# A change to a kernel

A Trainium2 kernel in raw Bass. Each change is traced through the code before it is run; then its result is given, and at the end why.

## The inputs

From the reference program:

~~~python
kernel_name = 'mk_flamingo_gated_d2_seqx_r8_c0b0f7'
~~~

The reference program's inputs, by name, type and shape:

~~~text
x: float32 [64, 64, 256]
ctx_512: float32 [64, 64, 64]
g_xattn: float32 [2]
g_ffn: float32 [2]
L0_ffn_gate_w: float32 [64, 256]
L0_ffn_gu_w: float32 [64, 128, 256]
L0_ffn_dp_w: float32 [64, 256, 64]
L0_ffn_sh_gate_w: float32 [64, 256]
L0_ffn_sh_up_w: float32 [64, 256]
L0_ffn_sh_down_w: float32 [256, 64]
L0_ffn_sh_gate1_w: float32 [1, 256]
L1_xattn_Wc: float32 [256, 256]
L1_xattn_bc: float32 [256]
L1_ffn_w_fc: float32 [1024, 256]
L1_ffn_w_proj: float32 [256, 1024]
~~~

## The kernel

This version passes the check below. Parts that the changes do not touch are left out, as marked.

~~~python
import numpy as np
import concourse.bass as bass
from concourse import mybir
ALU = mybir.AluOpType
ACT = mybir.ActivationFunctionType
AX = mybir.AxisListType
F32 = mybir.dt.float32
F16 = mybir.dt.float16
BF16 = mybir.dt.bfloat16
I32 = mybir.dt.int32
RMAX = bass.bass_isa.ReduceOp.max
P = 128
B, S, H = 64, 64, 256
C = 64
NT = B * S // P
G = 4
E, I = 64, 64
NPAIR = E // 2
CH = 512
NCH = B * S // CH
TPC = CH // P
KT = H // P
# ... lines 23 to 38 left out
LNB = 8
NYA = 8
# ... lines 41 to 46 left out
FLOOR = 1.5 * 2.0 ** 14
SHORT_GRID = 17.0
# ... lines 49 to 54 stand in the diff
    at, out = 0, {}
    for name, width in (("ident", P), ("ones0", 4 * 8), ("ones1", 2 * 4)):
# ... lines 57 to 59 left out
def attention_table():
# ... lines 61 to 66 left out
    put("ident", np.eye(P))
    for layer, (nk, d) in enumerate(LAYERS):
        pair = np.arange(nk // 2)[None, :, None]
# ... lines 70 to 121 left out
def known(t):
    return isinstance(t, int)
def stand_alone(eng, side):
    eng.sem_inc(side, 1)
def inside(t):
    return not known(t) or 0 <= t < NT
def past(t, n):
    return not known(t) or t >= n
# ... lines 130 to 142 left out
def tiles(eng, n, body, tail=0):
    body(0, 0)
    body(1, 1)
    with eng.Fori(2, n - tail - 1, 2) as t:
        body(t, 0)
        body(t + 1, 1)
    for t in range(n - tail, n):
        body(t, t % 2)
def flamingo_block(nc, x_in, ctx, ctxT, gates, consts, wpairs, wsmall, wshdown, wc_in, bc_in, wfc_in, wproj_in, out):
    sb = lambda name, shape, dt=F32: nc.alloc_sbuf_tensor(name, shape, dt)
    sem = nc.alloc_semaphore
    cols, CW = const_columns()
    x = sb("x", [P, NT, H])
    cst = sb("cst", [P, CW])
    region = sb("region", [P, EX1 * EW], F16)
    RW = region[:, :].rearrange("p (e w) -> p e w", w=EW)
    V = sb("V", [P, B, C])
    KH = sb("KH", [P, B, S], F16)
    KL = sb("KL", [P, B, S], F16)
    gate = sb("gate", [P, 4])
    tg = sb("tg", [P, 4])
    neghalf = sb("neghalf", [P, 1])
    epsilon = sb("epsilon", [P, 1])
    idx = sb("idx", [P, NT, 8], I32)
# ... lines 167 to 173 stand in the diff
    used = [0]
    def carve(shape, dt=F32):
        n = int(np.prod(shape))
        size = 4 if dt in (F32, I32) else 2
        a = used[0]
        used[0] += -(-n * size // 64) * 16
        assert used[0] <= arena_bytes // 4, used[0] * 4
        v = arena[:, a:a + -(-n * size // 4)]
        if dt != F32:
            v = v.bitcast(dt)
        if len(shape) == 2:
            v = v.rearrange("p (a b) -> p a b", b=shape[1])
        if len(shape) == 3:
            v = v.rearrange("p (a b c) -> p a b c", b=shape[1], c=shape[2])
        if len(shape) == 4:
            v = v.rearrange("p (a b c d) -> p a b c d", b=shape[1], c=shape[2], d=shape[3])
        return v
    W0 = C + 8
    XG = [carve([G, C + W0]) for _ in range(2)]
# ... lines 193 to 203 left out
    stage = [(carve([2 * KT, 2, I]), carve([2, H])) for _ in range(2)]
    used[0] = ont_at
    ONT = [carve([KT, P]) for _ in range(2)]
    XD = [carve([H]) for _ in range(2)]
# ... lines 208 to 215 left out
    XN = [carve([H]) for _ in range(2)]
    kept = V[:, :, :].rearrange("p b c -> p (b c)")
# ... lines 218 to 224 stand in the diff
    nv, su, ri, th, sg = ([carve([1]) for _ in range(2)] for _ in range(5))
    MR, EXL, WU, WD = ([carve([E]) for _ in range(2)] for _ in range(4))
# ... lines 227 to 234 left out
    shared = carve([H])
# ... lines 236 to 248 left out
    YS = [carve([GT, H]) for _ in range(2)]
    xs = [nc.dram_tensor(f"xs{h}", (XROWS, XW), F16, kind="Internal").ap() for h in range(NHALF)]
    ys = [nc.dram_tensor(f"ys{h}", (YROWS, H), F32, kind="Internal").ap() for h in range(NHALF)]
    used[0] = 0
    R, HS = ([carve([CH]) for _ in range(4)] for _ in range(2))
# ... lines 254 to 267 stand in the diff
    WF8 = hb[:, 8192:8192 + KT * FF].rearrange("p (k f) -> p k f", k=KT)
    WP8 = hb[:, 10240:10240 + NF * H].rearrange("p (f h) -> p f h", f=NF)
    H8 = [hb[:, 12288 + 4096 * n:12288 + 4096 * (n + 1)].rearrange("p (f t) -> p f t", f=NF) for n in range(2)]
    bank8 = nc.alloc_psum_tensor("bank", [P, 8 * 512], F32)
    bank = [bank8[:, n * 512:(n + 1) * 512] for n in range(8)]
# ... lines 273 to 275 left out
    ident = cv("ident")
# ... lines 277 to 287 left out
    d_small, d_late, d_w, d_route = (sem(n) for n in ("d_small", "d_late", "d_w", "d_route"))
    d_stage = [sem(f"d_stage{n}") for n in range(2)]
    d_xr = [sem(f"d_xr{i}") for i in range(4)]
    d_ya = [sem(f"d_ya{i}") for i in range(NYA)]
    sent = [sem(f"sent{i}") for i in range(2)]
    d_fill = sem("d_fill")
    d_ys = [sem(f"d_ys{i}") for i in range(2)]
    d_x, d_kt, d_ctx = ([sem(f"{n}{part}") for part in range(parts)] for n, parts in (("d_x", 3), ("d_kt", 2), ("d_ctx", 2)))
    FIRST = ((0, 8), (8, B))
    PIECES = (FIRST[0],) + tuple((8 + 14 * n, 22 + 14 * n) for n in range(4))
    d_wf = sem("d_wf")
# ... lines 299 to 313 stand in the diff
    LNS = [LNA, LNA, LNA, LND]
    xv = x_in.rearrange("(n p) h -> p n h", p=P)
    ov = out.rearrange("(n p) h -> p n h", p=P)
    def gu_view(t, at):
        return RW[:, bass.ds(2 * t, 2), at:at + KT * P].rearrange("p e (m i) -> p e m i", i=I)
    def tile_x(t):
        return x[:, bass.ds(t, 1), :].rearrange("p a h -> p (a h)") if not known(t) else x[:, t, :]
    def attention_shape(layer):
        nk, d = LAYERS[layer]
        return nk, d, nk // 2, C + nk, G * nk * S // 512, nk // 4
    rnames = ("hi", "lo", "tp", "xt", "lg", "top", "ex", "inner", "place", "whi", "rk", "small", "split", "base", "gu", "sth", "sih", "sih2", "sdn",
              "xadd", "cn", "table", "est")
    R_ = {n: sem("r_" + n) for n in rnames}
# ... lines 327 to 334 left out
    def place_at(step, t):
        return len(PLACE) * t + PLACE.index(step) + 1
# ... lines 337 to 343 stand in the diff
    with nc.Block() as block:
        def masks(layer):
# ... lines 346 to 349 left out
        def _(sp):
# ... lines 351 to 353 left out
            for n, g in enumerate(gates):
                sp.dma_start(gate[:, 2 * n:2 * n + 2], g.rearrange("(a d) -> a d", a=1).to_broadcast([P, 2])).then_inc(d_small, 16)
            def keys(part):
                b0, b1 = FIRST[part]
                for half in range(2):
                    sp.dma_start(KF[half * C:(half + 1) * C, b0 * S:b1 * S], ctxT[:, b0 * S:b1 * S]).then_inc(d_kt[part], 16)
            def values(part):
                b0, b1 = FIRST[part]
                for half in range(2):
                    sp.dma_start(V[half * S:(half + 1) * S, b0:b1, :], ctx[b0:b1].rearrange("b t c -> t b c")).then_inc(d_ctx[part], 16)
            keys(0)
            values(0)
            def pair(n, dst, done):
                sp.dma_start(dst[0].rearrange("p m e i -> p (m e i)"), wpairs[:, bass.ds(n, 1), 0:KT * 2 * P].rearrange("p a w -> p (a w)")).then_inc(done, 16)
                for e in range(2):
                    for half in range(2):
                        sp.dma_start(dst[1][half * I:(half + 1) * I, e, :], wpairs[e * I:(e + 1) * I, bass.ds(n, 1), KT * 2 * P:PW].rearrange("p a w -> p (a w)")).then_inc(done, 16)
# ... lines 371 to 376 left out
            sp.wait_ge(half_set, 3)
# ... lines 378 to 410 left out
            def fetch(g):
                v = rows(g)
                for q in range(TQ):
                    if g >= 2:
                        sp.wait_ge(R_["tp"], NT + (g - 2) * TQ + q + 1)
                    sp.dma_start(RAW[g % 2][q], xs[g // NG][bass.ds(v[q], P), :]).then_inc(d_xr[g % 4], 16)
                if g >= 4:
                    sp.wait_ge(M["gu"], (g - 3) * GT)
                sp.dma_start_transpose(XTD[g % 4], xs[g // NG][bass.ds(v[TQ], P), :]).then_inc(d_xr[g % 4], 16)
# ... lines 420 to 440 left out
                sp.wait_ge(d_ys[i], 16 * NGG // 2)
            sp.dma_start(KM[:, 0:2 * 4 * S].bitcast(F32), masks(1)).then_inc(d_late, 16)
# ... lines 443 to 449 stand in the diff
                    stand_alone(sp, side_s)
                    sp.dma_start(ov[:, bass.ds(c * TPC + 2 * i, 2), :], YO[i].rearrange("p (a h) -> p a h", h=H)).then_inc(stored[i], 16)
            for i in range(2):
                sp.wait_ge(stored[i], 16 * NCH)
        @block.gpsimd
        def _(pool):
            pool.memset(neghalf[:, :], -0.5).then_inc(half_set, 1)
            pool.memset(epsilon[:, :], EPS).then_inc(half_set, 1)
            pool.memset(ZERO, 0.0).then_inc(half_set, 1)
# ... lines 459 to 470 stand in the diff
                if layer == 0:
                    pool.wait_ge(d_small, 16 * 4)
# ... lines 473 to 478 stand in the diff
                for j in range(2):
                    for b in range(2):
# ... lines 481 to 493 stand in the diff
                        pool.wait_ge(wlo_done, 2 * t + 1)
                        stand_alone(pool, side_v)
                        pool.tensor_tensor(RW[I:P, bass.ds(2 * t, 2), KT * P:SW], stage[j][1][I:P],
                                           RW[I:P, bass.ds(2 * t, 2), KT * P:SW], ALU.subtract).then_inc(wlo_done, 1)
                        pool.wait_ge(wlo_done, 2 * t + 2)
                        stand_alone(pool, side_v)
# ... lines 500 to 514 stand in the diff
                    pool.wait_ge(d_ya[t % NYA], 16 * (8 * (t // NYA) + k))
                pool.indirect_dma_start(tile_x(t), None, ys[t // HT], bass.IndirectOffsetOnAxis(ap=idx[:, t, k:k + 1], axis=0),
                                        compute_op=ALU.add).then_inc(d_ya[t % NYA], 16)
# ... lines 518 to 528 stand in the diff
                    if n >= 2:
                        pool.wait_ge(sent[n % 2], 16 * (n // 2))
                    pool.indirect_dma_start(xs[t // HT], bass.IndirectOffsetOnAxis(ap=at_row[:, t, n % 8:n % 8 + 1], axis=0), ROW[t % NROW], None).then_inc(sent[n % 2], 16)
# ... lines 532 to 534 left out
                gather(0, n)
# ... lines 536 to 559 stand in the diff
                act.activation(CW8[n % 2], src, ACT.Abs, scale=FS[:, 18 + n // 2:19 + n // 2]).then_inc(F["wabs"], 1)
            act.wait_ge(d_small, 16 * 4)
            act.activation(tg[:, :], gate[:, :], ACT.Tanh).then_inc(tanh_done, 1)
# ... lines 563 to 567 left out
            def attention(layer, a):
                nk, d, npair, w, nmx, nsc = attention_shape(layer)
                def blocks(v, half):
                    at = v[half * S:(half + 1) * S, 0, half * d:(half + 1) * d]
                    return bass.AP(at.tensor, at.offset, [list(at.ap[0]), [4 * W0, 2], [w + 2 * d, npair], [1, d]])
                act.wait_ge(a["vd_set"], 6)
                if layer == 1:
                    act.wait_ge(d_ctx[0], 32 + 8 * 32)
                def exps(t, j, u):
# ... lines 577 to 581 left out
                    act.activation(EX[(u + (0 if nsc == 2 else 2 * j)) % 4], bank[4 + u % 2][:, :], ACT.Exp,
                                   scale=d ** -0.5).then_inc(a["ex_ready"], 1)
# ... lines 584 to 688 left out
            for g in range(NGG + 1):
# ... lines 690 to 702 left out
                if g >= 1:
# ... lines 704 to 707 left out
                        act.wait_ge(d_ys[i % 2], 16 * (i // 2))
# ... lines 709 to 725 stand in the diff
                    n = c * NF + f
                    act.wait_ge(F["r_ready"], n + 1)
                    if past(c, 1) or f >= 4:
                        act.wait_ge(F["hu_done"], n - 3)
                    act.activation(HS[f % 4], R[f % 4], ACT.Square).then_inc(F["hs_ready"], 1)
                for f in range(NF):
                    if past(c, 1) or f >= 4:
                        act.wait_ge(F["hs_ready"], c * NF + f - 3)
                    act.wait_ge(F["h_ready"], NCH * NF // FGRP + c * NF + f + 1)
                    act.activation(R[f % 4], bank[f % 4][:, :], ACT.Relu, scale=FS[:, 22:23]).then_inc(F["r_ready"], 1)
# ... lines 736 to 738 left out
            tiles(act, NCH, squares)
        @block.vector
        def _(dve):
            def low_keys(n):
                b0, b1 = PIECES[n]
                dve.wait_ge(kt_hi, n + 1)
                dve.tensor_tensor(KL[0:C, b0:b1, :].rearrange("p b t -> p (b t)"), KF[0:C, b0 * S:b1 * S],
                                  KH[0:C, b0:b1, :].rearrange("p b t -> p (b t)"), ALU.subtract).then_inc(kv_ready, 1)
            def stats(t, j, layer):
                n, l = STAT_BASE[layer] + t + 1, LNS[layer]
                dve.bn_stats(st[:, j, :], tile_x(t)).then_inc(l["stats"], 1)
# ... lines 750 to 761 stand in the diff
                if s == 0:
                    dve.wait_ge(d_wf, 32)
                    biggest(FS[:, 1:2], WF, F["wam"])
# ... lines 765 to 775 stand in the diff
                dve.tensor_scalar(cc, cc, FLOOR, None, ALU.max).then_inc(F[kind + "c_done"], 1)
                dve.wait_ge(F[kind + "c_done"], n + 1)
                dve.scalar_tensor_tensor(uu, src, inv, cc, ALU.mult, ALU.add).then_inc(F[kind + "u_done"], 1)
            def weight_rounding(n):
                part = slice((n % 2) * 2 * CH, (n % 2 + 1) * 2 * CH)
                src = (WF, WP)[n // 2][:, part]
                dst = (WF8, WP8)[n // 2].rearrange("p k f -> p (k f)")[:, part]
                quantise(src, FS[:, 12 + n // 2:13 + n // 2], CW8[n % 2], UW8[n % 2], n, "w")
                dve.wait_ge(F["wu_done"], n + 1)
                dve.tensor_tensor(dst, UW8[n % 2], CW8[n % 2], ALU.subtract).then_inc(F["w8_ready"], 1)
            def attention(layer, a):
                nk, d, npair, w, nmx, nsc = attention_shape(layer)
                gpu = G // nmx
                ln = 0 if layer == 0 else 2
                if layer == 0:
                    low_keys(0)
                    dve.wait_ge(tanh_done, 1)
# ... lines 793 to 800 stand in the diff
                                      keys[:, bass.ds(t * 2, 2), :].unsqueeze(2).to_broadcast([P, 2, nk, S]),
                                      m.unsqueeze(1).to_broadcast([P, 2, nk, S]), ALU.mult).then_inc(done, 1)
                def heads(ap):
                    return ap.rearrange("p (k g d) -> p g k d", g=G, d=d)
                def maxima(t, j, u):
                    n = t * nmx + u + 1
                    dve.wait_ge(a["mx_ready"], n)
                    dve.tensor_reduce(XG[j][:, u * gpu:(u + 1) * gpu, 2 * C:C + w],
                                      bank[2 + u % 2][:, :].rearrange("p (g k t) -> p g k t", g=gpu, t=S),
                                      AX.X, ALU.max).then_inc(a["mx_done"], 1)
                def step(t, j):
# ... lines 812 to 814 left out
                    if inside(t - 1):
                        o = bank[7][:, 0:G * w].rearrange("p (g w) -> p g w", g=G)
                        dve.wait_ge(a["ot_ready"], t)
                        dve.reciprocal(RC[:, :, 0:nk], o[:, :, C:w]).then_inc(a["rc_done"], 1)
# ... lines 819 to 821 left out
                    if inside(t - 1):
                        dve.wait_ge(a["rc_done"], t)
                        if layer == 1 and past(t, 3):
                            dve.wait_ge(a["ont_ready"], t - 2)
                        dve.tensor_tensor(heads(ON[1 - j]), o[:, :, 0:C].rearrange("p g (k d) -> p g k d", d=d),
                                          RC[:, :, 0:nk].unsqueeze(3).to_broadcast([P, G, nk, d]), ALU.mult).then_inc(a["on_ready"], 1)
                    if inside(t + 2):
                        if past(t, 0):
                            dve.wait_ge(a["sc_ready"], (t + 1) * 2 * nsc)
                        if layer == 0 and known(t) and t in (-2, 2, 3):
# ... lines 832 to 847 stand in the diff
                        dve.wait_ge(a["on_ready"], t)
                        dve.scalar_tensor_tensor(tile_x(t - 1), ON[1 - j], tg[:, 0:1], tile_x(t - 1), ALU.mult, ALU.add).then_inc(a["x_done"], 1)
                    if inside(t + 2):
# ... lines 851 to 877 stand in the diff
                            weight_scales((0, 1, 3)[t + 3])
                        elif t < 4:
# ... lines 880 to 886 left out
            dve.tensor_tensor(small_l[:, :, 0:E], smf[:, :, 0:E], small_h[:, :, 0:E], ALU.subtract).then_inc(R_["small"], 1)
            dve.tensor_tensor(small_l[:, :, E:E + 1], smf[:, :, E + 2 * I:E + 2 * I + 1], small_h[:, :, E:E + 1], ALU.subtract).then_inc(R_["small"], 1)
            dve.wait_ge(R_["split"], 2)
            dve.tensor_tensor(RW[:, E, SW:EW].rearrange("p (k w) -> p k w", k=KT), smf[:, :, E:E + 2 * I],
                              RW[:, E, 0:KT * P].rearrange("p (k w) -> p k w", k=KT), ALU.subtract).then_inc(R_["split"], 1)
            dve.tensor_tensor(RW[I:P, E, KT * P:SW], shared[I:P], RW[I:P, E, KT * P:SW], ALU.subtract).then_inc(R_["split"], 1)
            def normalise(t):
# ... lines 894 to 896 left out
                dve.wait_ge(l["rs"], STAT_BASE[1] + t + 1)
                dve.tensor_scalar(XN[t % 2], tile_x(t), mvr[:, t, 0:1], rsr[:, t, :], ALU.subtract, ALU.mult).then_inc(l["out"], 1)
            def low(t):
                dve.wait_ge(R_["hi"], t + 1)
                dve.tensor_tensor(ROW[t % NROW][:, H:2 * H], XN[t % 2], ROW[t % NROW][:, 0:H], ALU.subtract).then_inc(R_["lo"], 1)
            def shared_inner(t):
                dve.wait_ge(R_["sth"], t + 1)
                dve.scalar_tensor_tensor(SGU[0:I], STH[0:I], 1.0, bank[6][0:I, 0:P], ALU.add, ALU.mult).then_inc(R_["inner"], 1)
# ... lines 905 to 907 left out
                dve.tensor_tensor(SIN[0:I], bank[6][I:P, 0:P], SGU[0:I], ALU.mult).then_inc(R_["inner"], 1)
# ... lines 909 to 970 left out
                dve.bn_stats(st[:, t % 4, :], tile_x(t)).then_inc(l["stats"], 1)
# ... lines 972 to 1034 left out
            for g in range(NGG + 1):
# ... lines 1036 to 1038 left out
                if g < NGG:
# ... lines 1040 to 1048 left out
                    dve.tensor_tensor(IN[j], gub[j][I:P, :], SL[j], ALU.mult).then_inc(M["in"], 1)
                if g >= 1:
# ... lines 1051 to 1055 left out
                    dve.tensor_tensor(YS[i % 2][:, 0:2, :], yb[0], WS[i % 2][:, 0:2].unsqueeze(2).to_broadcast([P, 2, H]), ALU.mult).then_inc(M["ye"], 1)
                if g < NGG:
# ... lines 1058 to 1060 left out
                    dve.tensor_copy(IH[j][I:P], IH[j][0:I]).then_inc(M["ih2"], 1)
                    dve.tensor_tensor(IL[j][0:I], IN[j].rearrange("p (q t) -> p q t", q=GT), IH[j][0:I], ALU.subtract).then_inc(M["il"], 1)
# ... lines 1063 to 1110 stand in the diff
                    dve.wait_ge(F["hs_ready"], n + 1)
                    dve.tensor_scalar(CC[f % 4], HS[f % 4], SHORT_GRID, SHORT_FLOOR, ALU.mult, ALU.max).then_inc(F["hc_done"], 1)
                    dve.wait_ge(F["hc_done"], n + 1)
                    dve.tensor_tensor(UU[f % 4], CC[f % 4], HS[f % 4], ALU.subtract).then_inc(F["hu_done"], 1)
                    if f == 0 and past(c, 2):
                        dve.wait_ge(F["y_ready"], (c - 1) * 2)
                    dve.wait_ge(F["hu_done"], n + 1)
                    dve.tensor_tensor(H8[j][:, f, :], CC[f % 4], UU[f % 4], ALU.subtract).then_inc(F["h8_ready"], 1)
                if past(c, 1):
                    finish(c - 1, 1 - j)
            def finish(c, j):
                for i in range(2):
                    dve.wait_ge(F["y_ready"], 2 * c + i + 1)
                    if past(c, 1):
                        dve.wait_ge(stored[i], 16 * c)
                    dve.scalar_tensor_tensor(YO[i], bank[4 + 2 * j + i][:, :], FS[:, 23:24],
                                             x[:, bass.ds(c * TPC + 2 * i, 2), :].rearrange("p a h -> p (a h)"),
                                             ALU.mult, ALU.add).then_inc(F["y_done"], 1)
# ... lines 1129 to 1131 left out
        def _(pe):
            def attention(layer, a):
# ... lines 1134 to 1137 left out
                ln = STAT_BASE[0 if layer == 0 else 2]
                def maxima(t, j, u):
                    n = t * nmx + u
                    if past(t, 1) or u >= 2:
                        pe.wait_ge(a["mx_done"], n - 1)
# ... lines 1143 to 1171 left out
                def step(t, j):
# ... lines 1173 to 1198 left out
                    if inside(t + 2):
                        pe.wait_ge(LNA["out"], ln + t + 3)
                        if past(t, -1):
                            pe.wait_ge(a["q_ready"], t + 2)
                        if layer == 1 and past(t, 4):
                            pe.wait_ge(F["xf_ready"], t - 3)
# ... lines 1205 to 1207 left out
                        mm.then_inc(a["t1_ready"], 1)
                    if inside(t):
                        values(t, j, 0)
                    if inside(t + 1):
                        pe.wait_ge(a["mx_done"], (t + 2) * nmx)
                        if past(t, 0):
                            pe.wait_ge(a["q2_ready"], t + 1)
                        if layer == 1 and past(t, 2):
                            pe.wait_ge(a["x_done"], t - 1)
                        for g in range(G):
                            mm = pe.transpose(bank[1][0:w, g * P:(g + 1) * P], XG[1 - j][:, g, C:C + w], ident)
                        mm.then_inc(a["t2_ready"], 1)
                    if inside(t - 1) and layer == 1:
                        pe.wait_ge(a["on_ready"], t)
                        for k in range(KT):
                            mm = pe.transpose(bank[7][:, k * P:(k + 1) * P], ON[1 - j][:, k * P:(k + 1) * P], ident)
                        mm.then_inc(a["ont_ready"], 1)
                    if inside(t):
                        values(t, j, 1)
# ... lines 1227 to 1234 stand in the diff
                        pe.wait_ge(a["q_ready"], min(t + 3, NT) if known(t) else t + 3)
                        if past(t, 4):
                            pe.wait_ge(F["xf_ready"], t - 3)
# ... lines 1238 to 1245 stand in the diff
            pe.wait_ge(A[0]["x_done"], NT)
            pe.wait_ge(d_route, 16 * 5)
            def turn(t):
# ... lines 1249 to 1251 left out
                for n in range(2 * KT):
                    mm = pe.transpose(tpb[t % 2][:, n, :], ROW[t % NROW][:, n * P:(n + 1) * P], rcv("ident"))
# ... lines 1254 to 1339 left out
            def gate_up(g, q, v):
# ... lines 1341 to 1352 left out
                pe.matmul(wb[j][:, q:q + 1], xt[:, 2 * KT, :], rcv("sel")[:, bass.ds(v[q], 1)], start=True, stop=True).then_inc(M["gu"], 1)
# ... lines 1354 to 1377 left out
                if g >= 1:
                    down(g - 1, held[(g - 1) % 2])
# ... lines 1380 to 1385 stand in the diff
                    mm = pe.matmul(bank[at][:, :], WF8[:, k, f * P:(f + 1) * P], X8[:, k, bass.ds(c * CH, CH)],
                                   start=(k == 0), stop=(k == KT - 1))
                return mm
            def first_pass(c, j):
                pe.wait_ge(F["x8_ready"], c + 1)
                for f in range(NF):
                    if f % FGRP == 0 and past(c, 1):
                        pe.wait_ge(F["hm_done"], 2 * c + f // FGRP - 1)
                    mm = hidden(c, f, f)
                    if f % FGRP == FGRP - 1:
                        mm.then_inc(F["h_ready"], 1)
            def product(j, i, f):
                return pe.matmul(bank[4 + 2 * j + i // 2][:, (i % 2) * H:(i % 2 + 1) * H], H8[j][:, f, i * P:(i + 1) * P], WP8[:, f, :],
                                 start=(f == 0), stop=(f == NF - 1))
            def project(c, j):
                pe.wait_ge(F["h8_ready"], (c + 1) * NF)
                if past(c, 2):
                    pe.wait_ge(F["y_done"], 2 * c - 2)
                for i in range(TPC):
                    for f in range(NF):
                        mm = product(j, i, f)
                    if i % 2:
                        mm.then_inc(F["y_ready"], 1)
            def second_pass(c, j):
                for f in range(NF):
                    if past(c, 1) or f >= 4:
                        pe.wait_ge(F["r_ready"], c * NF + f - 3)
                    hidden(c, f, f % 4).then_inc(F["h_ready"], 1)
# ... lines 1414 to 1420 stand in the diff
            for f in range(NF):
                pe.wait_ge(F["h8_ready"], c * NF + f + 1)
                for i in (0, 2):
                    product(j, i, f)
            for i in (1, 3):
                for f in range(NF):
                    mm = product(j, i, f)
                mm.then_inc(F["y_ready"], 1)
# ... lines 1429 to 1465 left out
~~~

## The check

Each version is built for the chip and then run in the instruction-level simulator with its race detector on. The run must end, and the outputs must be finite and agree with the reference within bounds. A version can fail by a data race, a semaphore race, a deadlock, NaN or inf, wrong values, a read of memory that it has not written, or a refusal by the build. The simulator fills memory that was never written with NaN and refuses most reads of bytes that still belong to an earlier tile. The race detector takes semaphore waits and drains, with what follows from them, as order. Queue order serves between TensorE's matmuls and transposes, except in the row-tile case below; on another engine it does not order a compute instruction's write after an earlier compute instruction's read, whatever the distance. It also counts as data races, when nothing orders them, two engines on one PSUM bank and 32-partition quadrant, reads included; two matmuls from different row tiles of one tiling mode into one bank and quadrant; and two Pool instructions in which different Q7 cores both read or both write the same 16 partitions, the cores being counted from each operand's start partition. A wait on an engine's compute instruction covers its earlier compute instructions. Most reads of SBUF or PSUM bytes last written under another tensor's name are refused, padding included.

## Change 1, to the kernel above

~~~diff
--- before.py
+++ after.py
@@ -49,6 +49,7 @@
 SHORT_FLOOR = 1.5 * 2.0 ** -2
 ROOT_MAX = FP8_MAX ** 0.5
 FGRP = 4
+NX = 4
 LAST = (NT, NT + 2)
 LAYERS = ((8, 8), (4, 16))
 def const_columns():
@@ -167,7 +168,6 @@
     AM, HM, FS = sb("AM", [P, NT]), sb("HM", [P, NCH * NF // FGRP]), sb("FS", [P, 24])
     st = sb("st", [P, 4, 6])
     mv = sb("mv", [P, 4, 2])
-    ve = sb("ve", [P, 4, 1])
     rs = sb("rs", [P, 4, 1])
     arena_bytes = 43 * 1024 + 896
     arena = sb("arena", [P, arena_bytes // 4])
@@ -218,7 +218,7 @@
     kept16 = kept.bitcast(F16)
     ROW = [carve([XW], F16) for _ in range(4)] + [kept16[:, XW * n:XW * (n + 1)] for n in range(NROW - 4)]
     at_row = kept.bitcast(I32)[:, (NROW - 4) * XW // 2:(NROW - 4) * XW // 2 + NT * 8].rearrange("p (t k) -> p t k", k=8)
-    mvr, ver, rsr = carve([NT, 2]), carve([NT, 1]), carve([NT, 1])
+    mvr, rsr = carve([NT, 2]), carve([NT, 1])
     XT = [carve([2 * KT, P], F16) for _ in range(2)]
     LG = [carve([E + 1]) for _ in range(2)]
     v8, p8 = [carve([8]) for _ in range(2)], [carve([8]) for _ in range(2)]
@@ -254,14 +254,14 @@
     CC, UU = ([carve([CH], BF16) for _ in range(4)] for _ in range(2))
     used[0] = 4 * 4 * CH
     YO = [carve([2 * H]) for _ in range(2)]
-    CX = [arena[:, n * 2 * CH:(n + 1) * 2 * CH] for n in range(2)]
-    UX = [arena[:, n * 2 * CH:(n + 1) * 2 * CH] for n in range(2, 4)]
+    CX = [arena[:, n * 2 * CH:(n + 1) * 2 * CH] for n in range(NX)]
+    UX = [arena[:, n * 2 * CH:(n + 1) * 2 * CH] for n in range(NX, 2 * NX)]
     fr = region[:, :].bitcast(F32)
     XF = fr[:, 0:KT * NT * P].rearrange("p (k n) -> p k n", k=KT)
     WF = fr[:, 8192:8192 + KT * FF]
     WP = fr[:, 10240:10240 + NF * H]
     wc = fr[:, 22528:23040].rearrange("p (k h) -> p k h", k=KT)
-    bc, bcg = fr[:, 23040:23296], fr[:, 23296:23552]
+    bc, one_row = fr[0:1, 23040:23296], fr[0:1, 23296:23296 + P]
     hb = region[:, 24576:].bitcast(BF16)
     CW8, UW8 = ([fr[:, 12288 + 1024 * n:12288 + 1024 * (n + 1)] for n in (2 * m, 2 * m + 1)] for m in range(2))
     X8 = hb[:, 0:KT * NT * P].rearrange("p (k n) -> p k n", k=KT)
@@ -299,15 +299,15 @@
     stored = [sem(f"stored{i}") for i in range(2)]
     kt_hi, kv_ready, tanh_done = sem("kt_hi"), sem("kv_ready"), sem("tanh_done")
     whi_done, wlo_done = sem("whi_done"), sem("wlo_done")
-    bcg_done, half_set = sem("bcg_done"), sem("half_set")
+    half_set = sem("half_set")
     side_v = side_s = sem("side")
-    lnames = ("stats", "mv", "ve", "rs", "out")
+    lnames = ("stats", "mv", "rs", "out")
     LNA = {n: sem("ln_" + n) for n in lnames}
     LND = {n: sem("lnd_" + n) for n in lnames}
-    names = ("t1_ready", "q_hi", "q_ready", "kd_ready", "kl_ready", "bias_in", "vd_set", "vd_ready", "mx_ready", "mx_done", "t2_ready", "q2_ready",
+    names = ("t1_ready", "q_hi", "q_ready", "kd_ready", "kl_ready", "vd_set", "vd_ready", "mx_ready", "mx_done", "t2_ready", "q2_ready",
              "sc_ready", "ex_ready", "pv_ready", "pvs_ready", "ot_ready", "rc_done", "on_ready",
              "ont_ready", "onts_ready", "y_ready", "x_done")
-    later = ("bias_in", "ont_ready", "onts_ready", "y_ready")
+    later = ("ont_ready", "onts_ready", "y_ready")
     A = [{n: sem(f"{n}{layer}") for n in names if layer or n not in later} for layer in range(2)]
     KF = region[:, E * EW - 2 * B * S:E * EW].bitcast(F32)
     STAT_BASE = [0, NT, 2 * NT, 0]
@@ -337,7 +337,7 @@
     mnames = ("xd", "gu", "sl", "ws", "in", "ih", "ih2", "il", "dn", "ye", "ya")
     M = {n: sem("m_" + n) for n in mnames}
     NGG = NHALF * NG
-    fnames = ("tp_ready", "xf_ready", "am_done", "amx", "ams", "abs_ready", "c_done", "sx_ready", "u_done", "x8_ready",
+    fnames = ("one", "tp_ready", "xf_ready", "am_done", "amx", "ams", "abs_ready", "c_done", "sx_ready", "u_done", "x8_ready",
               "wam", "was", "wabs", "wc_done", "wu_done", "w8_ready", "hm_done",
               "hr", "fs", "h_ready", "r_ready", "hs_ready", "hc_done", "hu_done", "h8_ready", "y_ready", "y_done")
     F = {n: sem("f_" + n) for n in fnames}
@@ -443,7 +443,7 @@
             sp.dma_start(WF, wfc_in).then_inc(d_wf, 16)
             sp.dma_start(WP, wproj_in).then_inc(d_wf, 16)
             sp.dma_start(wc, wc_in).then_inc(d_late, 16)
-            sp.dma_start(bc, bc_in.rearrange("(a d) -> a d", a=1).to_broadcast([P, H])).then_inc(d_late, 16)
+            sp.dma_start(bc, bc_in.rearrange("(a d) -> a d", a=1)).then_inc(d_late, 16)
             with sp.Fori(0, NCH) as c:
                 for i in range(2):
                     sp.wait_ge(F["y_done"], 2 * c + i + 1)
@@ -459,12 +459,8 @@
             pool.wait_ge(half_set, 3)
             pool.memset(KL[C:P, :, :].rearrange("p b t -> p (b t)"), 1.0).then_inc(half_set, 1)
             pool.wait_ge(half_set, 4)
-            def rstd(t, j, layer):
-                n, l = STAT_BASE[layer] + t + 1, LNS[layer]
-                pool.wait_ge(l["mv"], n)
-                pool.tensor_tensor(ve[:, j, :], mv[:, j, 1:2], epsilon[:, :], ALU.add).then_inc(l["ve"], 1)
-                pool.wait_ge(l["ve"], n)
-                pool.tensor_tensor(rs[:, j, :], ve[:, j, :], neghalf[:, :], ALU.pow).then_inc(l["rs"], 1)
+            def rstd(mean_var, dst, done, n):
+                pool.tensor_scalar(dst, mean_var, epsilon[:, :], neghalf[:, :], ALU.add, ALU.pow).then_inc(done, n)
             def attention(layer, a):
                 nk, d, npair, w, _, _ = attention_shape(layer)
                 ones = cv(f"ones{layer}")
@@ -473,6 +469,7 @@
                 else:
                     pool.wait_ge(M["ye"], NGG)
                     pool.wait_ge(M["ya"], NGG)
+                    pool.memset(one_row, 1.0).then_inc(F["one"], 1)
                 for j in range(2):
                     pool.memset(VD[j].rearrange("p b w -> p (b w)"), 0.0).then_inc(a["vd_set"], 1)
                 pool.wait_ge(a["vd_set"], 2)
@@ -481,13 +478,21 @@
                         pool.tensor_copy(VD[j][:, b, 0:npair * w].rearrange("p (n w) -> p n w", w=w)[:, :, C:w],
                                          ones.rearrange("p (n k) -> p n k", k=nk)).then_inc(a["vd_set"], 1)
                 def step(t, j):
-                    if layer == 1 and inside(t - 2):
-                        rstd(t - 2, 2 + j, 3)
-                    if inside(t + 3):
-                        rstd(t + 3, 1 - j, 0 if layer == 0 else 2)
-                    if layer == 1 and inside(t):
-                        pool.wait_ge(LNA["out"], STAT_BASE[2] + t + 1)
-                        pool.tensor_tensor(tile_x(t), tile_x(t), bcg, ALU.add).then_inc(a["bias_in"], 1)
+                    if layer == 0 and inside(t + 3):
+                        pool.wait_ge(LNA["mv"], t + 4)
+                        rstd(mv[:, 1 - j, 1:2], rs[:, 1 - j, :], LNA["rs"], 1)
+                    if layer == 1:
+                        post, pre = inside(t - 2), inside(t + 4)
+                        if post:
+                            pool.wait_ge(LND["mv"], t - 1)
+                        if pre:
+                            pool.wait_ge(LNA["mv"], STAT_BASE[2] + t + 5)
+                        if post and pre:
+                            rstd(mv[:, j:3 + j:2, 1:2], rs[:, j:3 + j:2, :], LND["rs"], 1)
+                        elif post:
+                            rstd(mv[:, 2 + j, 1:2], rs[:, 2 + j, :], LND["rs"], 1)
+                        elif pre:
+                            rstd(mv[:, j, 1:2], rs[:, j, :], LND["rs"], 1)
                     if layer == 0 and inside(t):
                         pool.wait_ge(whi_done, 2 * t + 2)
                         pool.tensor_tensor(gu_view(t, SW), stage[j][0].rearrange("p m e i -> p e m i"), gu_view(t, 0), ALU.subtract).then_inc(wlo_done, 1)
@@ -500,15 +505,12 @@
                 if layer == 0:
                     sweep(pool, step, LAST[layer])
                 else:
+                    pool.wait_ge(LNA["mv"], STAT_BASE[2] + 1)
+                    rstd(mv[:, 0, 1:2], rs[:, 0, :], LND["rs"], 1)
                     for t in range(-3, LAST[layer] + 1):
                         for n in range(9 * (t + 3) // 2, min(9 * (t + 4) // 2, 8 * HT)):
                             gather(HT, n)
                         step(t, t % 2)
-                        if t == -2:
-                            pool.wait_ge(F["wam"], 2)
-                            pool.partition_all_reduce(FS[:, 4:6], FS[:, 1:3], P, RMAX).then_inc(F["amx"], 1)
-                        if t == NT - 1:
-                            pool.partition_all_reduce(FS[:, 14:15], FS[:, 1:2], P, RMAX).then_inc(F["amx"], 1)
             def gather(first, n):
                 t, k = first + n // (8 * GT) * GT + n % GT, n // GT % 8
                 if k:
@@ -518,11 +520,8 @@
             attention(0, A[0])
             pool.wait_ge(A[0]["x_done"], NT)
             for t in range(0, NT, LNB):
-                n, l = STAT_BASE[1] + t + LNB, LNS[1]
-                pool.wait_ge(l["mv"], n)
-                pool.tensor_tensor(ver[:, t:t + LNB, :], mvr[:, t:t + LNB, 1:2], epsilon[:, :].unsqueeze(1).to_broadcast([P, LNB, 1]), ALU.add).then_inc(l["ve"], LNB)
-                pool.wait_ge(l["ve"], n)
-                pool.tensor_tensor(rsr[:, t:t + LNB, :], ver[:, t:t + LNB, :], neghalf[:, :].unsqueeze(1).to_broadcast([P, LNB, 1]), ALU.pow).then_inc(l["rs"], LNB)
+                pool.wait_ge(LNA["mv"], STAT_BASE[1] + t + LNB)
+                rstd(mvr[:, t:t + LNB, 1:2], rsr[:, t:t + LNB, :], LNA["rs"], LNB)
             for t in range(NT):
                 pool.wait_ge(R_["place"], place_at("low", t))
                 for n in range(t * 8, t * 8 + 8):
@@ -536,24 +535,18 @@
             for i in range(2):
                 pool.wait_ge(d_ys[i], 16 * NGG // 2)
             attention(1, A[1])
-            pool.wait_ge(F["am_done"], NT + 1)
-            pool.partition_all_reduce(FS[:, 3:4], FS[:, 0:1], P, RMAX).then_inc(F["amx"], 1)
-            def rounded_x(c, j):
-                if known(c) and c == 0:
-                    return
+            for c in range(1, NCH):
+                cx, ux = CX[c % NX], UX[c % NX]
                 pool.wait_ge(F["sx_ready"], c)
                 pool.wait_ge(F["c_done"], c + 1)
-                pool.tensor_tensor(UX[j], UX[j], CX[j], ALU.add).then_inc(F["u_done"], 1)
+                pool.tensor_tensor(ux, ux, cx, ALU.add).then_inc(F["u_done"], 1)
                 pool.wait_ge(F["u_done"], c + 1)
-                pool.tensor_tensor(X8[:, :, bass.ds(c * CH, CH)], UX[j].rearrange("p (k t) -> p k t", k=KT),
-                                   CX[j].rearrange("p (k t) -> p k t", k=KT), ALU.subtract).then_inc(F["x8_ready"], 1)
-            tiles(pool, NCH, rounded_x)
-            pool.wait_ge(F["hr"], 1)
-            pool.partition_all_reduce(FS[:, 7:8], FS[:, 6:7], P, RMAX).then_inc(F["amx"], 1)
+                pool.tensor_tensor(X8[:, :, c * CH:(c + 1) * CH], ux.rearrange("p (k t) -> p k t", k=KT),
+                                   cx.rearrange("p (k t) -> p k t", k=KT), ALU.subtract).then_inc(F["x8_ready"], 1)
         @block.scalar
         def _(act):
             def weight_magnitudes(n):
-                act.wait_ge(F["was"], 3)
+                act.wait_ge(F["was"], 4)
                 if n >= 2:
                     act.wait_ge(F["w8_ready"], n - 1)
                 src = (WF, WP)[n // 2][:, (n % 2) * 2 * CH:(n % 2 + 1) * 2 * CH]
@@ -709,17 +702,15 @@
                     act.activation(YS[i % 2][:, 2, :], yb[1][:, 0, :], ACT.Copy, scale=WS[i % 2][:, 2:3])
                     act.activation(YS[i % 2][:, 3, :], yb[1][:, 1, :], ACT.Copy, scale=WS[i % 2][:, 3:4]).then_inc(M["ya"], 1)
             attention(1, A[1])
-            act.wait_ge(F["ams"], 4)
+            act.wait_ge(F["ams"], 5)
             act.wait_ge(F["xf_ready"], NT)
-            def magnitudes(c, j):
-                if past(c, 2):
-                    act.wait_ge(F["x8_ready"], c - 1)
-                act.activation(CX[j].rearrange("p (k t) -> p k t", k=KT), XF[:, :, bass.ds(c * CH, CH)], ACT.Abs,
-                               scale=FS[:, 17:18]).then_inc(F["abs_ready"], 1)
-                if past(c, 1):
-                    act.activation(UX[j].rearrange("p (k t) -> p k t", k=KT), XF[:, :, bass.ds(c * CH, CH)], ACT.Copy,
-                                   scale=FS[:, 11:12]).then_inc(F["sx_ready"], 1)
-            tiles(act, NCH, magnitudes)
+            for c in range(NCH):
+                if c >= NX:
+                    act.wait_ge(F["x8_ready"], c - NX + 1)
+                part = XF[:, :, c * CH:(c + 1) * CH]
+                act.activation(CX[c % NX].rearrange("p (k t) -> p k t", k=KT), part, ACT.Abs, scale=FS[:, 17:18]).then_inc(F["abs_ready"], 1)
+                if c >= 1:
+                    act.activation(UX[c % NX].rearrange("p (k t) -> p k t", k=KT), part, ACT.Copy, scale=FS[:, 11:12]).then_inc(F["sx_ready"], 1)
             act.wait_ge(F["fs"], 1)
             def squares(c, j):
                 def square(f):
@@ -750,12 +741,13 @@
                 dve.wait_ge(l["stats"], n)
                 stand_alone(dve, side_v)
                 dve.bn_aggr(mv[:, j, :], st[:, j, :]).then_inc(l["mv"], 1)
-            def norm(t, j, layer, dst, src):
-                l = LNS[layer]
-                dve.wait_ge(l["rs"], STAT_BASE[layer] + t + 1)
+            def norm(j, dst, src, done):
                 for d in dst[:-1]:
                     dve.tensor_scalar(d, src, mv[:, j, 0:1], rs[:, j, :], ALU.subtract, ALU.mult)
-                dve.tensor_scalar(dst[-1], src, mv[:, j, 0:1], rs[:, j, :], ALU.subtract, ALU.mult).then_inc(l["out"], 1)
+                dve.tensor_scalar(dst[-1], src, mv[:, j, 0:1], rs[:, j, :], ALU.subtract, ALU.mult).then_inc(done, 1)
+            def everywhere(dst, n, turns, done):
+                dve.wait_ge(F["amx"], turns)
+                dve.tensor_reduce(dst, bank[7][:, 0:n * P].rearrange("p (n t) -> p n t", n=n), AX.X, ALU.max).then_inc(done, 1)
             def biggest(dst, src, done):
                 dve.tensor_reduce(dst, src, AX.X, ALU.max, apply_absolute_value=True).then_inc(done, 1)
             def weight_scales(s):
@@ -765,11 +757,12 @@
                 elif s == 1:
                     biggest(FS[:, 2:3], WP, F["wam"])
                 else:
-                    dve.wait_ge(F["amx"], 1)
+                    everywhere(FS[:, 4:6], 2, 1, F["was"])
+                    dve.wait_ge(F["was"], 1)
                     dve.tensor_scalar(FS[:, 9:11], FS[:, 4:6], 1.0 / FP8_MAX, 1e-6, ALU.mult, ALU.max).then_inc(F["was"], 1)
-                    dve.wait_ge(F["was"], 1)
+                    dve.wait_ge(F["was"], 2)
                     dve.reciprocal(FS[:, 12:14], FS[:, 9:11]).then_inc(F["was"], 1)
-                    dve.wait_ge(F["was"], 2)
+                    dve.wait_ge(F["was"], 3)
                     dve.tensor_scalar(FS[:, 18:20], FS[:, 12:14], GRID, None, ALU.mult).then_inc(F["was"], 1)
             def quantise(src, inv, cc, uu, n, kind):
                 dve.wait_ge(F[{"w": "wabs", "": "abs_ready"}[kind]], n + 1)
@@ -793,8 +786,6 @@
                     dve.wait_ge(half_set, 4)
                 else:
                     dve.wait_ge(d_late, 16 * 3)
-                    dve.tensor_scalar(bcg, bc, tg[:, 1:2], None, ALU.mult).then_inc(bcg_done, 1)
-                    dve.wait_ge(bcg_done, 1)
                 def diagonal(t, dst, keys, n, done):
                     m = KM[:, n * nk * S:(n + 1) * nk * S].rearrange("p (k t) -> p k t", k=nk)
                     dve.tensor_tensor(dst[:, :, 0:nk * S].rearrange("p b (k t) -> p b k t", k=nk),
@@ -832,16 +823,22 @@
                             dve.wait_ge(kv_ready, {-2: 1, 2: 2, 3: len(PIECES)}[t])
                         diagonal(t + 2, KD1[j], KH, 0, a["kd_ready"])
                         diagonal(t + 2, KD2[j], KL, 1, a["kl_ready"])
+                    if layer == 1 and inside(t - 3):
+                        dve.wait_ge(LND["rs"], t + 4)
+                        if past(t, 5):
+                            dve.wait_ge(F["tp_ready"], t - 4)
+                        norm(3 - j, [XD[1 - j]], tile_x(t - 3), LND["out"])
                     if layer == 1 and inside(t - 2):
                         dve.wait_ge(a["x_done"], t - 1)
                         stand_alone(dve, side_v)
                         stats(t - 2, 2 + j, 3)
-                    if layer == 1 and inside(t + 3):
-                        dve.wait_ge(d_ya[(t + 3) % NYA], 16 * 8 * ((t + 3) // NYA + 1))
-                    if inside(t + 3):
-                        if layer == 0 and known(t) and t == -3:
+                    if layer == 1 and inside(t - 3):
+                        dve.wait_ge(LND["out"], t - 2)
+                        dve.tensor_reduce(AM[:, bass.ds(t - 3, 1)], XD[1 - j], AX.X, ALU.max, apply_absolute_value=True).then_inc(F["am_done"], 1)
+                    if layer == 0 and inside(t + 3):
+                        if known(t) and t == -3:
                             dve.wait_ge(d_x[0], 16)
-                        if layer == 0 and known(t) and t in (1, 3):
+                        if known(t) and t in (1, 3):
                             dve.wait_ge(d_x[(t + 1) // 2], 16)
                         stats(t + 3, 1 - j, ln)
                     if inside(t - 1) and layer == 0:
@@ -851,27 +848,28 @@
                         dve.wait_ge(a["q_hi"], t + 3)
                         dve.tensor_tensor(Q1[j][C:P], bank[0][C:P, :].rearrange("p (g s) -> p g s", g=G),
                                           Q1[j][C:P], ALU.subtract).then_inc(a["q_ready"], 1)
-                    if layer == 1 and inside(t - 2):
-                        if past(t, 4):
-                            dve.wait_ge(F["tp_ready"], t - 3)
-                        norm(t - 2, 2 + j, 3, [XD[j]], tile_x(t - 2))
                     if inside(t + 3):
                         if past(t, -1):
                             dve.wait_ge(a["t2_ready"], t + 2)
-                        norm(t + 3, 1 - j, ln, [XG[1 - j][:, :, r * C:(r + 1) * C].rearrange("p g (k d) -> p g k d", d=d) for r in range(2)],
-                             heads(tile_x(t + 3)))
-                    if layer == 1 and inside(t - 2):
-                        dve.wait_ge(LND["out"], t - 1)
-                        dve.tensor_reduce(AM[:, bass.ds(t - 2, 1)], XD[j], AX.X, ALU.max, apply_absolute_value=True).then_inc(F["am_done"], 1)
+                        if layer == 0:
+                            dve.wait_ge(LNA["rs"], t + 4)
+                        else:
+                            dve.wait_ge(LND["rs"], t + 4)
+                        norm(1 - j, [XG[1 - j][:, :, r * C:(r + 1) * C].rearrange("p g (k d) -> p g k d", d=d) for r in range(2)],
+                             heads(tile_x(t + 3)), LNA["out"])
+                    if layer == 1 and inside(t + 4):
+                        dve.wait_ge(d_ya[(t + 4) % NYA], 16 * 8 * ((t + 4) // NYA + 1))
+                        stats(t + 4, j, ln)
                     if inside(t - 1) and layer == 1:
                         dve.wait_ge(a["y_ready"], t)
-                        dve.wait_ge(a["bias_in"], t)
                         dve.scalar_tensor_tensor(tile_x(t - 1), bank[1][:, 0:H], tg[:, 1:2], tile_x(t - 1), ALU.mult, ALU.add).then_inc(a["x_done"], 1)
                     if layer == 0 and known(t) and -1 <= t < 3:
                         low_keys(t + 2)
                 if layer == 0:
                     sweep(dve, step, LAST[layer])
                 else:
+                    dve.wait_ge(d_ya[0], 16 * 8)
+                    stats(0, 0, ln)
                     for t in range(-3, LAST[layer] + 1):
                         step(t, t % 2)
                         if t < 0:
@@ -1063,48 +1061,45 @@
             attention(1, A[1])
             dve.wait_ge(F["am_done"], NT)
             biggest(FS[:, 0:1], AM[:, :], F["am_done"])
-            dve.wait_ge(F["amx"], 3)
+            everywhere(FS[:, 3:4], 1, 2, F["ams"])
+            dve.wait_ge(F["ams"], 1)
             dve.tensor_scalar(FS[:, 8:9], FS[:, 3:4], 1.0 / FP8_MAX, 1e-6, ALU.mult, ALU.max).then_inc(F["ams"], 1)
-            dve.wait_ge(F["ams"], 1)
+            dve.wait_ge(F["ams"], 2)
             dve.reciprocal(FS[:, 11:12], FS[:, 8:9]).then_inc(F["ams"], 1)
-            dve.wait_ge(F["ams"], 2)
+            dve.wait_ge(F["ams"], 3)
             dve.tensor_scalar(FS[:, 17:18], FS[:, 11:12], GRID, None, ALU.mult).then_inc(F["ams"], 1)
             dve.tensor_tensor(FS[:, 16:17], FS[:, 8:9], FS[:, 9:10], ALU.mult).then_inc(F["ams"], 1)
-            dve.wait_ge(F["ams"], 4)
-            def round_x(c, j):
-                both = lambda ap: ap.rearrange("p (k t) -> p k t", k=KT)
-                if past(c, 2):
-                    dve.wait_ge(F["x8_ready"], c - 1)
-                if known(c) and c == 0:
-                    quantise(XF[:, :, 0:CH], FS[:, 11:12], both(CX[j]), both(UX[j]), c, "")
-                    dve.wait_ge(F["u_done"], 1)
-                    dve.tensor_tensor(X8[:, :, 0:CH], both(UX[j]), both(CX[j]), ALU.subtract).then_inc(F["x8_ready"], 1)
-                else:
-                    dve.wait_ge(F["abs_ready"], c + 1)
-                    dve.tensor_scalar(CX[j], CX[j], FLOOR, None, ALU.max).then_inc(F["c_done"], 1)
-            def first_pass(c, j):
-                if not known(c) or c + 1 < NCH:
-                    round_x(c + 1, 1 - j)
+            dve.wait_ge(F["ams"], 5)
+            def grid_x(c):
+                dve.wait_ge(F["abs_ready"], c + 1)
+                dve.tensor_scalar(CX[c % NX], CX[c % NX], FLOOR, None, ALU.max).then_inc(F["c_done"], 1)
+            both = lambda ap: ap.rearrange("p (k t) -> p k t", k=KT)
+            quantise(XF[:, :, 0:CH], FS[:, 11:12], both(CX[0]), both(UX[0]), 0, "")
+            dve.wait_ge(F["u_done"], 1)
+            dve.tensor_tensor(X8[:, :, 0:CH], both(UX[0]), both(CX[0]), ALU.subtract).then_inc(F["x8_ready"], 1)
+            grid_x(1)
+            for c in range(NCH):
+                if c + 2 < NCH:
+                    grid_x(c + 2)
                 for half in range(2):
                     n = 2 * c + half
                     dve.wait_ge(F["h_ready"], n + 1)
-                    dve.tensor_reduce(HM[:, bass.ds(n, 1)], bank8[:, half * FGRP * CH:(half + 1) * FGRP * CH], AX.X, ALU.max).then_inc(F["hm_done"], 1)
-            round_x(0, 0)
-            tiles(dve, NCH, first_pass, 2)
+                    dve.tensor_reduce(HM[:, n:n + 1], bank8[:, half * FGRP * CH:(half + 1) * FGRP * CH], AX.X, ALU.max).then_inc(F["hm_done"], 1)
             dve.wait_ge(F["hm_done"], 2 * NCH)
             dve.tensor_reduce(FS[:, 6:7], HM[:, :], AX.X, ALU.max).then_inc(F["hr"], 1)
-            dve.wait_ge(F["amx"], 4)
+            everywhere(FS[:, 7:8], 1, 3, F["ams"])
+            dve.wait_ge(F["ams"], 6)
             dve.tensor_scalar(FS[:, 20:21], FS[:, 7:8], 0.0, FS[:, 16:17], ALU.max, ALU.mult).then_inc(F["ams"], 1)
-            dve.wait_ge(F["ams"], 5)
+            dve.wait_ge(F["ams"], 7)
             dve.tensor_scalar(FS[:, 21:22], FS[:, 20:21], 1.0 / ROOT_MAX, 1e-3, ALU.mult, ALU.max).then_inc(F["ams"], 1)
-            dve.wait_ge(F["ams"], 6)
+            dve.wait_ge(F["ams"], 8)
             dve.reciprocal(FS[:, 20:21], FS[:, 21:22]).then_inc(F["ams"], 1)
-            dve.wait_ge(F["ams"], 7)
+            dve.wait_ge(F["ams"], 9)
             dve.tensor_tensor(FS[:, 22:23], FS[:, 20:21], FS[:, 16:17], ALU.mult).then_inc(F["fs"], 1)
             dve.tensor_scalar(FS[:, 15:16], FS[:, 21:22], FS[:, 21:22], FS[:, 10:11], ALU.mult, ALU.mult).then_inc(F["ams"], 1)
-            dve.wait_ge(F["ams"], 8)
+            dve.wait_ge(F["ams"], 10)
             dve.tensor_scalar(FS[:, 23:24], FS[:, 15:16], tg[:, 3:4], None, ALU.mult).then_inc(F["ams"], 1)
-            dve.wait_ge(F["ams"], 9)
+            dve.wait_ge(F["ams"], 11)
             def rounding(c, j):
                 for f in range(NF):
                     n = c * NF + f
@@ -1227,8 +1222,9 @@
                     if inside(t - 1) and layer == 1:
                         pe.wait_ge(a["onts_ready"], t)
                         pe.wait_ge(a["q2_ready"], min(t + 2, NT) if known(t) else t + 2)
+                        pe.matmul(bank[1][:, 0:H], one_row, bc, start=True, stop=False)
                         for k in range(KT):
-                            mm = pe.matmul(bank[1][:, 0:H], ONT[1 - j][:, k, :], wc[:, k, :], start=(k == 0), stop=(k == KT - 1))
+                            mm = pe.matmul(bank[1][:, 0:H], ONT[1 - j][:, k, :], wc[:, k, :], start=False, stop=(k == KT - 1))
                         mm.then_inc(a["y_ready"], 1)
                     if layer == 1 and inside(t - 3):
                         pe.wait_ge(LND["out"], t - 2)
@@ -1238,8 +1234,14 @@
                         for k in range(KT):
                             mm = pe.transpose(bank[0][:, k * P:(k + 1) * P], XD[1 - j][:, k * P:(k + 1) * P], ident)
                         mm.then_inc(F["tp_ready"], 1)
+                    if layer == 1 and known(t) and t == -1:
+                        pe.wait_ge(F["wam"], 2)
+                        for n in range(2):
+                            mm = pe.transpose(bank[7][:, n * P:(n + 1) * P], FS[:, 1 + n:2 + n].to_broadcast([P, P]), ident)
+                        mm.then_inc(F["amx"], 1)
                 if layer == 1:
                     pe.wait_ge(d_late, 16 * 3)
+                    pe.wait_ge(F["one"], 1)
                 pe.wait_ge(A[layer]["vd_set"], 6)
                 sweep(pe, step, LAST[layer])
             attention(0, A[0])
@@ -1380,6 +1382,11 @@
             pe.wait_ge(M["ye"], NGG)
             pe.wait_ge(M["ya"], NGG)
             attention(1, A[1])
+            def spread(src):
+                pe.transpose(bank[7][:, 0:P], src.to_broadcast([P, P]), ident).then_inc(F["amx"], 1)
+            pe.wait_ge(F["am_done"], NT + 1)
+            spread(FS[:, 0:1])
+            pe.wait_ge(F["ams"], 1)
             pe.wait_ge(F["w8_ready"], 4)
             def hidden(c, f, at):
                 for k in range(KT):
@@ -1414,7 +1421,8 @@
                 if past(c, 1):
                     project(c - 1, 1 - j)
             tiles(pe, NCH, first_pass)
-            pe.wait_ge(F["hm_done"], 2 * NCH)
+            pe.wait_ge(F["hr"], 1)
+            spread(FS[:, 6:7])
             tiles(pe, NCH, second_pass)
             c, j = NCH - 1, (NCH - 1) % 2
             pe.wait_ge(F["y_done"], 2 * c - 2)
~~~

### Trace

1. Hunks in order.
- `NX = 4`; `ve` dropped; `ver` dropped from the carve, so later arena pieces move down.
- `CX`/`UX`: four slots each, at arena words 0..4095 and 4096..8191.
- `bc` shrinks to partition 0; `bcg` becomes `one_row`, [1,128].
- Semaphores `bcg_done`, `ve`, `bias_in` go; `one` is added.
- SP loads `bc` into one partition.
- Pool: `rstd` is one `tensor_scalar`; layer 1 batches the tiles t-2 and t+4; the bias add and all `partition_all_reduce` go; `rounded_x` becomes a static loop.
- ACT: thresholds 4 and 5; static magnitudes loop with reuse distance NX.
- DVE: `everywhere` reduces bank 7; post-norm moves to tile t-3, stats to t+4; `was`/`ams` are renumbered; static first pass.
- PE: bias matmul into bank 1; broadcast transposes into bank 7 at t == -1, after attention, and after the first pass.

2. `LND["rs"]` counts in layer 1. NT = 32 and the loop runs t = -3..34. One increment precedes the loop (tile 0), then one per step with post or pre. Pre holds for t = -3..27 and post for 2..33, so every step -3..33 gives exactly one, also when both are batched. After step t-1 the count is 1 + (t+3) = t+4. DVE waits for t+4 before normalising tile t+3 (its rs made at step t-1) and tile t-3 (also made at step t-1). At t = -3 it waits for 1; at t = 10 for 14; at t = 34 for 38 = 1 + 37. All counts meet.

3. Slots of `mv` and `rs`. Tile t+4 uses slot j, tile t-2 uses 2+j; `j:3+j:2` gives {0,2} or {1,3}. `norm(1 - j, ...)` for t+3 and `norm(3 - j, ...)` for t-3 have the right parity. Could Pool overwrite rs[j] while DVE still reads it for tile t+2 (norm at step t-1)? Pool waits `LNA["mv"]` ≥ 64+t+5; that `bn_aggr` itself waited on a `bn_stats` issued after the norm, so it orders the read. Slot 2+j: tile t-4 is normalised at step t-1, and `LND["mv"]` ≥ t-1 comes from step t. The `mv` rewrites have the same `stats` wait in front.

4. Does the earlier stats deadlock with gathers? Pool issues gathers before `step(t)`, up to 9*(t+4)//2. DVE step t waits for tile t+4. With GT = 4 (YS entries 0..3 are used), tile 28's last gather is n = 124: at t = 24 the bound is 126, so it is issued before Pool step 24, just when DVE step 24 needs it. Tile 29 needs n = 125, also there; tile 30 needs 126, issued at t = 25, wanted at 26; tile 31 needs 127, wanted at 27. Tile 16 needs n = 28, issued by t = 3, wanted at 12. Tile 24 needs n = 92, issued at t = 17, wanted at 20. The tight case holds.

5. `XD` after the move. Step t writes XD[1-j] with tile t-3; its former tile t-5 was transposed under `tp_ready` count t-4, which is what `past(t, 5)` waits for. The `AM` reduce of tile t-5 at step t-2 is covered by the `LND["out"]` wait of step t-1, on a later DVE instruction. PE transposes tile t-3 at step t after `LND["out"]` ≥ t-2: matching. x of tile t-3 was written at step t-2 and waited at t-1 by `x_done`.

6. Bias through PE. `one_row` [1,128] stationary and `bc` [1,256] moving are both on partition 0: K = 1, output [128,256] fp32 in bank 1. `start=True` clears the bits, then two K = 128 matmuls accumulate; the sum times tg[1] equals the former gated bias plus projection. Who writes `one_row`? Pool's memset after `M["ye"]` and `M["ya"]`, when the expert weights there are used up; PE waits `F["one"]` ≥ 1 and `d_late` ≥ 48 (KM, wc, bc). Words 23296..23423 touch neither wc nor bc. Is a K = 1 matmul beside a K = 128 one a row-tile conflict? The stated race concerns different row tiles of one tiling mode; these differ in mode, and the skill page on PSUM has matmuls land in issue order. The bank's earlier readers are covered by the `q2_ready` wait just above and the `x_done` wait before t2, and at t = 31 and 32, where no t2 is left, by the `on_ready` ≥ t wait before the ONT transposes.

7. Broadcast transpose. `FS[:, 1:2].to_broadcast([P, P])` transposed gives out[i, j] = FS[j], so a free-axis max equals the all-partition max, on every partition. `amx` totals 1, 2, 3, and `everywhere` asks 1, 2, 3. At t = -1 PE waits `wam` ≥ 2, made by DVE after step -2, and DVE reads after step -1: no cycle, since DVE step -1 needs nothing behind that transpose.

8. Could PE overwrite bank 7 before DVE's reduce? Bank 7 holds ot and ONT of tile t-1, so its first further use is tile 0. The ot write is in left-out lines; the ONT transposes stand at step 1. PE step 0 already waits `mx_done` ≥ 2*nmx, from maxima of tile 1 at DVE step 0, after the reduce. A step-1 write is therefore ordered. For `spread(FS[:, 0:1])`, PE then waits `ams` ≥ 1 before `hidden` reaches bank 7. For the third, the next write of bank 7 is `project(1, 1)`, behind `h8_ready`, later in DVE than `everywhere`. The write itself follows `hr`, covering DVE's HM reads.

9. `was`: reduce 1, scale 2, reciprocal 3, grid 4; ACT waits 4. `ams`: 1, 2, 3, 4, 5, and ACT waits 5; then 6 (reduce), 7, 8, 9, 10, 11, each waited for before its use. FS[:, 20:21] is rewritten only after wait 8. No stale scalar is read.

10. Four-slot rounding. ACT at c = 4 waits `x8_ready` ≥ 1 (chunk 0, DVE), at c = 7 ≥ 4. Can Pool's chunk 1 raise `x8_ready` before DVE's chunk 0? Pool waits `c_done` ≥ 2, from `grid_x(1)`, issued after the DVE X8 write, so the wait covers it. `sx_ready` is c for chunk c; `u_done` is 1 from DVE, then c+1 from Pool. DVE at c = 5 calls `grid_x(7)`: ACT chunk 7 needs chunks 0..3 rounded, which needs `c_done` ≤ 4, already given. No loop.

11. Memory for that. UX ends at word 8192; the arena has 44928/4 = 11232 words, and YO starts at 8192. R, HS, CC and UU alias CX/UX but start after `fs`, which follows all `x8_ready` through PE and `hr`. Attention buffers below word 8192: ACT writes only after `ams` ≥ 5 and `xf_ready` ≥ NT, past the last PE transposes. X8 shares bytes with CW8/UW8; the DVE write follows the weight rounding and its `u_done` wait, and Pool's follows `c_done`.

12. Operands. Pool's `tensor_scalar` takes SBUF only, with fp32 [P,1] scalars of one dtype; `half_set` waits cover their memsets. `everywhere` has one PSUM input. Carves stay 64-byte multiples, so the shift breaks no alignment. No wait on `bias_in`, `ve` or `bcg_done` survives in printed lines.

13. Weighing: every count, slot and alias closes. The riskiest new access is DVE's read of bank 7 at t = -1 against PE's next use, closed by `pe.wait_ge(a["mx_done"], (t + 2) * nmx)`; the K = 1 bias matmul comes next. The forecast is a pass.

Verdict before the run: it passes the check (chance of passing: 82 in 100).

### Result

The version was refused by the build.

~~~text
AssertionError: tensor_scalar on nc.gpsimd: op0=add and op1=pow must each be one of bypass, add, subtract, mult, max, min, is_equal, is_gt, is_ge, is_le, is_lt, the Pool engine's TENSOR_SCALAR op set (neuron-cc: NCC_IXCG966 "Instruction engine check failed (Pool)"; a bit-vector op pair is a Vector-engine-only form there, NCC_IBIR766). not_equal and the bit-vector ops run on nc.vector.tensor_scalar; divide, pow, mod and abs_max on neither engine's tensor_scalar
  line 506, in attention: sweep(pool, step, LAST[layer])
  line 133, in sweep: step(t, t % 2)
  line 483, in step: rstd(mv[:, 1 - j, 1:2], rs[:, 1 - j, :], LNA["rs"], 1)
  line 463, in rstd: pool.tensor_scalar(dst, mean_var, epsilon[:, :], neghalf[:, :], ALU.add, ALU.pow).then_inc(done, n)
~~~

## Trying a fix

The message says that a Pool `tensor_scalar` may not take `op1=pow`; `op0=add` is in its list. The change folded two former `tensor_tensor` instructions, an add of `epsilon` and a `pow` with `neghalf`, into one `pool.tensor_scalar(..., ALU.add, ALU.pow)` in `rstd`. The first step of layer 0 reaches it, so the build stops there; the layer 1 calls and the `mvr` loop use the same helper. The list rules out `pow` on the Vector engine's `tensor_scalar` too. A repair has to supply the two `tensor_tensor` instructions, with a wait or an explicit drain between them, since the second reads what the first wrote. The sum can stand in `dst`, so no scratch tile returns, but here a `ve` semaphore does. Its totals equal those of `rs`: t+4 in layer 0, `STAT_BASE[1] + t + LNB` in between, and in layer 1 one before the loop, then t+5. Mending the helper keeps the paired call.

~~~diff
--- before.py
+++ after.py
@@ -302,5 +302,5 @@
     half_set = sem("half_set")
     side_v = side_s = sem("side")
-    lnames = ("stats", "mv", "rs", "out")
+    lnames = ("stats", "mv", "ve", "rs", "out")
     LNA = {n: sem("ln_" + n) for n in lnames}
     LND = {n: sem("lnd_" + n) for n in lnames}
@@ -460,6 +460,11 @@
             pool.memset(KL[C:P, :, :].rearrange("p b t -> p (b t)"), 1.0).then_inc(half_set, 1)
             pool.wait_ge(half_set, 4)
-            def rstd(mean_var, dst, done, n):
-                pool.tensor_scalar(dst, mean_var, epsilon[:, :], neghalf[:, :], ALU.add, ALU.pow).then_inc(done, n)
+            def rstd(mean_var, dst, l, n, total):
+                eps, power = epsilon[:, :], neghalf[:, :]
+                if len(dst.shape) == 3:
+                    eps, power = (v.unsqueeze(1).to_broadcast([P, dst.shape[1], 1]) for v in (eps, power))
+                pool.tensor_tensor(dst, mean_var, eps, ALU.add).then_inc(l["ve"], n)
+                pool.wait_ge(l["ve"], total)
+                pool.tensor_tensor(dst, dst, power, ALU.pow).then_inc(l["rs"], n)
             def attention(layer, a):
                 nk, d, npair, w, _, _ = attention_shape(layer)
@@ -481,5 +486,5 @@
                     if layer == 0 and inside(t + 3):
                         pool.wait_ge(LNA["mv"], t + 4)
-                        rstd(mv[:, 1 - j, 1:2], rs[:, 1 - j, :], LNA["rs"], 1)
+                        rstd(mv[:, 1 - j, 1:2], rs[:, 1 - j, :], LNA, 1, t + 4)
                     if layer == 1:
                         post, pre = inside(t - 2), inside(t + 4)
@@ -489,9 +494,9 @@
                             pool.wait_ge(LNA["mv"], STAT_BASE[2] + t + 5)
                         if post and pre:
-                            rstd(mv[:, j:3 + j:2, 1:2], rs[:, j:3 + j:2, :], LND["rs"], 1)
+                            rstd(mv[:, j:3 + j:2, 1:2], rs[:, j:3 + j:2, :], LND, 1, t + 5)
                         elif post:
-                            rstd(mv[:, 2 + j, 1:2], rs[:, 2 + j, :], LND["rs"], 1)
+                            rstd(mv[:, 2 + j, 1:2], rs[:, 2 + j, :], LND, 1, t + 5)
                         elif pre:
-                            rstd(mv[:, j, 1:2], rs[:, j, :], LND["rs"], 1)
+                            rstd(mv[:, j, 1:2], rs[:, j, :], LND, 1, t + 5)
                     if layer == 0 and inside(t):
                         pool.wait_ge(whi_done, 2 * t + 2)
@@ -507,5 +512,5 @@
                 else:
                     pool.wait_ge(LNA["mv"], STAT_BASE[2] + 1)
-                    rstd(mv[:, 0, 1:2], rs[:, 0, :], LND["rs"], 1)
+                    rstd(mv[:, 0, 1:2], rs[:, 0, :], LND, 1, 1)
                     for t in range(-3, LAST[layer] + 1):
                         for n in range(9 * (t + 3) // 2, min(9 * (t + 4) // 2, 8 * HT)):
@@ -522,5 +527,5 @@
             for t in range(0, NT, LNB):
                 pool.wait_ge(LNA["mv"], STAT_BASE[1] + t + LNB)
-                rstd(mvr[:, t:t + LNB, 1:2], rsr[:, t:t + LNB, :], LNA["rs"], LNB)
+                rstd(mvr[:, t:t + LNB, 1:2], rsr[:, t:t + LNB, :], LNA, LNB, STAT_BASE[1] + t + LNB)
             for t in range(NT):
                 pool.wait_ge(R_["place"], place_at("low", t))
~~~

The baseline built with Pool `tensor_tensor` add and `pow`, and those forms return. Each `ve` total counts the adds issued so far, so no wait can starve. The sum enters `rs` no earlier than the fused result would have, behind the same `mv` waits, and only the `pow` raises `rs`. The new risk is small: the strided pair slice and its broadcast. The build stopped early, so the bias matmul with K = 1, the broadcast transposes and the bank 7 reads remain untried. Chance of passing: 68 in 100.

The patched version passed the check.

The run confirms that the add and the `pow` as `tensor_tensor`, with a `ve` wait between, build and pass, and the rest of change 1 with them; it was not run on a chip. The patch cures the fault. It gives up the fused instruction and brings back one wait and the `ve` semaphores. The text before the run said that a repair has to supply two `tensor_tensor` instructions; that is stricter than the message, whose list has `add`, so only the `pow` had to leave `tensor_scalar`. The t-2 and t+4 batching stays, and `ve` and `ver` stay dropped. No other printed Pool `tensor_scalar` asks for `pow`.

## Why change 1 failed

The rule comes from the message: each op of a Pool `tensor_scalar` must be in that instruction's own set, and `pow` is outside it. The kernel before the change took the same power through `pool.tensor_tensor(rs[:, j, :], ve[:, j, :], neghalf[:, :], ALU.pow)`, after an add into `ve` and a wait on `l["ve"]`. That instruction takes `pow`, which is what protected these lines. The counts, slots and banks of the rest play no part.

On a chip. The build refuses this version, so no program exists and nothing reaches a chip.

The trace in hindsight. Step 12 went wrong: "Pool's `tensor_scalar` takes SBUF only, with fp32 [P,1] scalars of one dtype". It checked the memory and the dtype of the operands and the memsets behind them, and never the two ops, `ALU.add, ALU.pow`. That the engine accepts `pow` in this instruction was assumed without being stated or tested. Step 13 then forecast a pass, which was false, and named the bank 7 read and the K = 1 matmul as the risks.

The printed diff showed that the instruction kind changed. The removed lines use `pool.tensor_tensor` with `ALU.pow`, and the added line uses `pool.tensor_scalar`. No printed `tensor_scalar` of the passing kernel uses `pow`. That only makes the op unproven; the refusal itself follows from the builder's rule, which the message states.

Step 1 had already noted "`rstd` is one `tensor_scalar`", so the place was visited and not tested. The recounts of `LND["rs"]` in step 2 and of `was` and `ams` in step 9 agree with the code, and the patched version, which keeps those counts, passed.

To carry over. When a change writes a Pool `tensor_scalar`, by fusing two `tensor_tensor` instructions or in any other way, check each ALU op against the set that this instruction allows on this engine. `pow` accepted in `tensor_tensor` does not show that `tensor_scalar` takes it.
